# A change to a kernel

A Trainium2 kernel in Tile for eight cores. Each change is traced through the code before it is run; then its result is given, and at the end why.

## The kernel

This version passes the check below. Parts that the changes do not touch are left out, as marked.

~~~python
import numpy as np
import ml_dtypes
import concourse.bass as bass
import concourse.tile as tile
from concourse import mybir
from concourse.kernels.custom_comms.mesh import tile_mesh_allgather_device
F32 = mybir.dt.float32
F32R = mybir.dt.float32r
F16 = mybir.dt.float16
BF = mybir.dt.bfloat16
ALU = mybir.AluOpType
ACTF = mybir.ActivationFunctionType
AX = mybir.AxisListType
GROUPS = [list(range(8))]
T, D, NB = 2048, 128, 16
E = 16
# ... lines 17 to 44 left out
def rev(ap):
    dims = [list(d) for d in ap.ap]
    st, n = dims[-1]
    dims[-1] = [-st, n]
    return bass.AP(ap.tensor, ap.offset + st * (n - 1), dims)
def bc(ap, shape):
    return ap.to_broadcast(list(shape))
def exact(tc, I, out, tabs):
    nc = tc.nc
    V, S, PE, SP = nc.vector, nc.scalar, nc.tensor, nc.sync
    cf_d, csz_d, mk_d = tabs
    from contextlib import ExitStack
    with ExitStack() as es:
        cp = es.enter_context(tc.sbuf_pool(name="x_const", bufs=1))
        wk = es.enter_context(tc.sbuf_pool(name="x_work", bufs=1))
        pp = es.enter_context(tc.psum_pool(name="x_ps", bufs=1))
# ... lines 61 to 69 left out
        X = load(I["attn_a_x"][0, :, :].rearrange("(b p) c -> p b c", p=128), (128, NB, 128), "x")
# ... lines 71 to 76 left out
        SP.dma_start(out=tri[:], in_=mk_d[:, 0, 7, :])
        V.tensor_copy(out=trf[:], in_=tri[:])
# ... lines 79 to 81 left out
        V.tensor_scalar(out=band[:, 15, :], in0=ops[:, 0:128], scalar1=0.5, scalar2=-3.0e38, op0=ALU.is_lt, op1=ALU.mult)
# ... lines 83 to 86 left out
        V.tensor_reduce(out=ind[:], in_=idf[:].rearrange("p (h d) -> p h d", d=8), axis=AX.X, op=ALU.add)
        def sqrt_inv(o, v, bias, scale=1.0):
# ... lines 89 to 182 left out
        def ffn():
            with ExitStack() as st:
                fp = st.enter_context(tc.sbuf_pool(name="x_ffn", bufs=1))
                Wf = {}
                for nm in "qkvo":
                    Wf[nm] = fp.tile([128, E, 128], F32, name="x_W" + nm)
# ... lines 189 to 197 left out
                sg = fp.tile([128, E], F32, name="x_sg")
# ... lines 199 to 248 left out
                with tc.For_i(0, NB, 1) as b:
# ... lines 250 to 256 left out
                    V.tensor_copy(out=y[:].unsqueeze(1), in_=X[:, bass.ds(b, 1), :])
                    for e in range(E):
                        V.scalar_tensor_tensor(out=y[:], in0=mm(oT[:], Wf["o"][:, e, :], 128), scalar=rw[:, 0, e:e + 1], in1=y[:],
                                               op0=ALU.mult, op1=ALU.add)
                    V.tensor_copy(out=X[:, bass.ds(b, 1), :], in_=y[:].unsqueeze(1))
        ffn()
        with ExitStack() as st:
            sp_ = st.enter_context(tc.sbuf_pool(name="x_ssm", bufs=1))
            def ld(src, shape, name):
                t = sp_.tile(list(shape), F32, name="x_" + name)
                b_ = wk.tile(list(shape), BF, name="xb_" + name, tag="xb", bufs=2)
                SP.dma_start(out=b_[:], in_=src)
                V.tensor_copy(out=t[:], in_=b_[:])
                return t
            Wt = ld(I["attn_b_W_toP"][:, :], (128, 64), "toP")
            WF = ld(I["attn_b_W_F"][:, :], (128, 64), "WF")
            U = ld(I["attn_b_W_U"][:, :, :].rearrange("d p a -> d (p a)"), (128, 256), "U")
            Vv = ld(bc(I["attn_b_W_V"][:, :].flatten().unsqueeze(0), (128, 256)), (128, 256), "WV")
            lamW = ld(I["attn_b_W_lam"][:, :], (64, 64), "lamW")
            Bm = ld(I["attn_b_B_mat"][:, :], (64, 64), "Bm")
            Cm = ld(I["attn_b_C_mat"][:, :], (64, 64), "Cm")
            fP = ld(I["attn_b_W_fromP"][:, :], (64, 128), "fP")
            V.tensor_tensor(out=U[:], in0=U[:], in1=Vv[:], op=ALU.mult)
            us = sp_.tile([128, 64], F32, name="x_us")
            V.tensor_reduce(out=us[:], in_=U[:].rearrange("d (p a) -> d p a", a=4), axis=AX.X, op=ALU.add)
            V.tensor_tensor(out=Wt[:], in0=Wt[:], in1=us[:], op=ALU.add)
            car = sp_.tile([64, 1], F32, name="x_car")
            V.memset(car[:], 0.0)
            def sigm(src, name):
                g = wk.tile([64, 128], F32, name=name)
                V.tensor_scalar(out=g[:], in0=src, scalar1=-80.0, scalar2=None, op0=ALU.max)
                S.activation(out=g[:], in_=g[:], func=ACTF.Exp, scale=-1.0)
                V.tensor_scalar(out=g[:], in0=g[:], scalar1=1.0, scalar2=None, op0=ALU.add)
                V.reciprocal(out=g[:], in_=g[:])
                return g
            with tc.For_i(0, NB, 1) as b:
# ... lines 293 to 295 left out
                Fg = sigm(mm(WF[:], xnT[:], 128, 64), "x_Fg")
                lam = sigm(mm(lamW[:], Fg[:], 128, 64), "x_lam")
                s = wk.tile([64, 128], F32, name="x_s")
                V.tensor_tensor_scan(out=s[:], data0=lam[:], data1=mm(Bm[:], t[:], 128, 64), initial=car[:], op0=ALU.mult, op1=ALU.add)
                V.tensor_copy(out=car[:], in_=s[:, 127:128])
                V.tensor_tensor(out=t[:], in0=mm(Cm[:], s[:], 128, 64), in1=t[:], op=ALU.add)
                y = wk.tile([128, 128], F32, name="x_y3")
                V.tensor_tensor(out=y[:], in0=mm(t[:], fP[:], 128), in1=xb[:], op=ALU.add)
                V.tensor_copy(out=X[:, bass.ds(b, 1), :], in_=y[:].unsqueeze(1))
        ffn()
        Xb = cp.tile([128, NB, 128], BF, name="x_Xb")
        V.tensor_copy(out=Xb[:], in_=X[:])
        SP.dma_start(out=out[0, :, :].rearrange("(b p) c -> p b c", p=128), in_=Xb[:])
def kernel(tc, ins, outs):
    nc = tc.nc
    V, S, G, PE, SP = nc.vector, nc.scalar, nc.gpsimd, nc.tensor, nc.sync
    out = outs[0]
    I = {k.replace("L0_", ""): v for k, v in ins.items()}
# ... lines 314 to 319 left out
    gp = tc.sbuf_pool(name="good", bufs=1)
# ... lines 321 to 323 left out
    with es:
        cp = es.enter_context(tc.sbuf_pool(name="const", bufs=1))
        wk = es.enter_context(tc.sbuf_pool(name="work", bufs=2))
        one = es.enter_context(tc.sbuf_pool(name="one", bufs=1))
        pid = nc.partition_id()
        msA = es.enter_context(ExitStack())
        msA.enter_context(tc.manual_schedule(engines={mybir.EngineType.SP, mybir.EngineType.DVE, mybir.EngineType.PE, mybir.EngineType.Activation, mybir.EngineType.Pool}))
        xsrc = I["attn_a_x"][0, :, :].rearrange("(b p) c -> p b c", p=128)
        offs = (pid, 15 - pid)
        xo = cp.tile([128, 2, 128], BF, name="xo")
# ... lines 334 to 340 stand in the diff
        for i in range(4):
            SP.dma_start(out=x_sb[:, 4 * i:4 * i + 4, :], in_=xsrc[:, 4 * i:4 * i + 4, :])
        S.dma_start(out=Wraw[:, 20:148], in_=I["attn_a_Wq"][:, :])
# ... lines 344 to 350 stand in the diff
        for k in range(2):
            SP.dma_start(out=xo[:, k:k + 1, :], in_=xsrc[:, bass.ds(offs[k], 1), :])
        identf = identf_t[:]
        cenf = cp.tile([128, 128], F32, name="cenf")
        ident = cb[:, 0:128]
        cen = cb[:, 128:256]
        tri01 = cb[:, 256:384]
        Wo = cp.tile([128, 128], BF, name="Wo")
        sim = cp.tile([128, E], BF, name="sim")
        WU = cp.tile([128, 64, 4], BF, name="WU")
# ... lines 361 to 366 stand in the diff
            Wp[nm] = cp.tile([128, E, 128], BF, name="Wp_" + nm)
        def warmer(pool, tag="warm"):
            w = pool.tile([128, 512], F32, name="warm", tag=tag)
# ... lines 370 to 373 left out
        eps = cp.tile([128, 4], F32, name="eps")
        ones_b = cp.tile([128, 128], BF, name="ones_b")
# ... lines 376 to 381 left out
        V.memset(eps[:, 0:1], 1e-5)
        V.memset(eps[:, 1:2], 1e-12)
        V.memset(eps[:, 2:3], 1e-17)
        V.memset(eps[:, 3:4], 1.0)
        V.memset(ones_b[:], 1.0)
# ... lines 387 to 389 left out
        G.memset(VZ[:].bitcast(F32), 0.0)
        G.tensor_copy(out=VZ[:, 0:8, 16:17], in_=bc(ones_f[:, 0:1].unsqueeze(1), (128, 8, 1)))
        G.tensor_copy(out=VZ[:, 8:24, 33:34], in_=bc(ones_f[:, 0:1].unsqueeze(1), (128, 16, 1)))
# ... lines 393 to 396 left out
        pS = psA.enter_context(tc.psum_pool(name="pS", bufs=3))
        pO = psA.enter_context(tc.psum_pool(name="pO", bufs=1))
# ... lines 399 to 403 left out
        for dst, src in ((Wraw[:, 8:10], Wraw[:, 2:4]), (Wraw[:, 10:12], Wraw[:, 0:2]),
                         (wr3[:, :, 0:2], wq3[:, :, 2:4]), (wr3[:, :, 2:4], wq3[:, :, 0:2])):
            G.tensor_copy(out=dst, in_=src)
        bq3 = bia[:, 20:148].rearrange("p (h d) -> p h d", d=8)
        br3 = bia[:, 148:212].rearrange("p (h d) -> p h d", d=4)
        for dst, src in ((bia[:, 8:10], bia[:, 2:4]), (bia[:, 10:12], bia[:, 0:2]),
                         (br3[:, :, 0:2], bq3[:, :, 2:4]), (br3[:, :, 2:4], bq3[:, :, 0:2])):
            G.tensor_copy(out=dst, in_=src)
        G.memset(QT[64:128], 0.0)
        for i in range(4):
            xT_ps = pO.tile([128, 1024], BF, name="xT_ps%d" % i, tag="o%d" % i)
# ... lines 415 to 418 left out
            S.copy(out=xT[:, 4 * i:4 * i + 4, :], in_=xT_ps[:, 0:512].rearrange("p (b c) -> p b c", c=128))
            for j in range(4):
                V.bn_stats(out=st[:, 4 * i + j, :], in_=x_sb[:, 4 * i + j, :])
        S.copy(out=Wc[:], in_=Wc_ps[:, 0:212])
# ... lines 423 to 425 left out
        V.tensor_tensor(out=d1[:], in0=st[:, :, 1], in1=st[:, :, 4], op=ALU.subtract)
        V.tensor_tensor(out=d2[:], in0=st[:, :, 2], in1=st[:, :, 5], op=ALU.add)
        V.scalar_tensor_tensor(out=d1[:], in0=d1[:], scalar=32.0, in1=d1[:], op0=ALU.mult, op1=ALU.mult)
        V.tensor_tensor(out=d2[:], in0=d2[:], in1=d1[:], op=ALU.add)
        S.activation(out=d1[:], in_=d2[:], func=ACTF.Ln, scale=1.0 / 128.0, bias=eps[:, 0:1])
        S.activation(out=rz[:, 8:24], in_=d1[:], func=ACTF.Exp, scale=-0.5)
        S.activation(out=rz[:, 0:8], in_=rev(d1[:, 0:8]), func=ACTF.Exp, scale=-0.5)
        V.tensor_tensor(out=Wl[:], in0=Wc_ps[:, 0:212], in1=Wc[:], op=ALU.subtract)
        kv_ps = pS.tile([128, 512], F32, name="kv_ps", tag="S")
        kv3 = kv_ps[:, 0:480].rearrange("p (b c) -> p b c", c=20)
        for z in list(range(8, 24)) + list(range(8)):
# ... lines 437 to 446 stand in the diff
        q_ps = pO.tile([128, 512], F32, name="q_ps", tag="o1")
        for k in range(2):
            PE.matmul(q_ps[:, k * 192:(k + 1) * 192], lhsT=xTo[:, k, :], rhs=Wc[:, 20:212], start=True, stop=False)
            PE.matmul(q_ps[:, k * 192:(k + 1) * 192], lhsT=xTo[:, k, :], rhs=Wl[:, 20:212], start=False, stop=True)
        warm_up = warmer(pO, "o2")
        warm_up(5)
        kv = cp.tile([128, 24, 12], F32, name="kv")
# ... lines 454 to 462 stand in the diff
        Vw = cp.tile([128, 17, 34], F32R, name="Vw")
        kr = cp.tile([128, 24, 2, 4], F32, name="kr")
        V.tensor_tensor(out=kr[:, :, 0, :], in0=kv[:, :, 0:4], in1=csz[:, :, 0:4], op=ALU.mult)
        V.tensor_tensor(out=kr[:, :, 1, :], in0=kv[:, :, 8:12], in1=csz[:, :, 4:8], op=ALU.mult)
        V.tensor_tensor(out=kv[:, :, 0:4], in0=kr[:, :, 0, :], in1=kr[:, :, 1, :], op=ALU.add)
        for a, b, c in ((0, 8, 0), (8, 24, 24)):
            n = b - a
            V.tensor_copy(out=KZ[:, a:b, c:c + 16].rearrange("p s (r d) -> p s r d", d=8),
                          in_=bc(kv[:, a:b, 0:8].unsqueeze(2), (128, n, 2, 8)))
            V.tensor_tensor(out=KZ[:, a:b, c + 16:c + 24], in0=kv[:, a:b, 0:8], in1=KZ[:, a:b, c:c + 8], op=ALU.subtract)
        Kw = cp.tile([128, 18, 64], BF, name="Kw")
        G.memset(Kw[:, 17:18, :], 0.0)
        V.tensor_copy(out=Kw[:, 0:17, :], in_=KZ[:, bass.ds(7 - pid, 17), :])
        kt_ps = pS.tile([128, 1024], BF, name="kt_ps", tag="S")
        kt9_ps = pO.tile([128, 1024], BF, name="kt9_ps", tag="m")
# ... lines 478 to 480 left out
        for i in range(2):
            S.copy(out=KT[0:64, 9 * i:9 * i + 8, :], in_=kt3[64 * i:64 * i + 64, :, :])
        S.copy(out=KT[0:64, 8, :], in_=kt9_ps[0:64, 0:128])
        rso = cp.tile([128, 2], F32, name="rso")
        cso = cp.tile([128, 2, 8], F32, name="cso")
        for k in range(2):
            V.tensor_copy(out=rso[:, k:k + 1], in_=rz[:, bass.ds(offs[k] + 8, 1)])
# ... lines 488 to 494 stand in the diff
        qt = cp.tile([128, 2, 2, 16, 4], F32, name="qt")
        V.tensor_tensor(out=qt[:, 0], in0=q0[:, :, :, 0:4], in1=bc(cso[:, :, 0:4].unsqueeze(2), (128, 2, 16, 4)), op=ALU.mult)
        V.tensor_tensor(out=qt[:, 1], in0=qr0, in1=bc(cso[:, :, 4:8].unsqueeze(2), (128, 2, 16, 4)), op=ALU.mult)
        V.tensor_tensor(out=q0[:, :, :, 0:4], in0=qt[:, 0], in1=qt[:, 1], op=ALU.add)
        for k in range(2):
            c = 24 * k
            V.tensor_copy(out=QTOK[:, :, c:c + 8], in_=q0[:, k])
            G.tensor_copy(out=QTOK[:, :, c + 16:c + 24], in_=q0[:, k])
            V.tensor_tensor(out=QTOK[:, :, c + 8:c + 16], in0=q0[:, k], in1=QTOK[:, :, c:c + 8], op=ALU.subtract)
        G.tensor_copy(out=Vw[:], in_=VZ[:, bass.ds(7 - pid, 17), :])
        warm_up(5)
        QT3 = QT[:].rearrange("p (n c) -> p n c", c=128)
        for hf in range(2):
            qt_ps = pO.tile([128, 1024], BF, name="qt_ps%d" % hf, tag="o%d" % (3 * hf))
            qt3 = qt_ps[:].rearrange("p (g c) -> p g c", c=128)
            for g in range(4):
                PE.transpose(qt3[:, g, :], QTOK[:, 2 * (4 * hf + g):2 * (4 * hf + g) + 2, :].rearrange("p a b -> p (a b)"), ident)
# ... lines 512 to 524 stand in the diff
        SP.dma_start(out=Wo[:], in_=I["attn_a_Wo"][:, :])
        for nm in ("k", "v", "q", "o"):
            SP.dma_start(out=Wp[nm][:], in_=I["ffn_%s_proj" % nm][:, :, :].rearrange("e c h -> c e h"))
        SP.dma_start(out=mask[:], in_=mk_d[:, :, bass.ds(7 - pid, 8), :])
        scA = float(1.0 / np.sqrt(np.float32(8.0)))
        O_t = [pO.tile([128, 512], F32, name="O%d" % c, tag="o%d" % c) for c in range(4)]
# ... lines 531 to 538 left out
        sg = cp.tile([128, E], F32, name="sg")
        simf = cp.tile([128, E], F32, name="simf")
        sim2 = cp.tile([128, E], F32, name="sim2")
        simn = cp.tile([128, E], F32, name="simn")
        simc = cp.tile([128, E], F32, name="simc")
        Y = cp.tile([128, 64, 4], F32, name="Y")
        Weff = cp.tile([128, 64], F32, name="Weff")
# ... lines 546 to 552 stand in the diff
        identh = identh_t[:]
        big = cp.tile([128, 2, 8], F32, name="big")
# ... lines 555 to 562 stand in the diff
                s_ps = pS.tile([128, 512], F32, name="s_ps", tag="S")
                PE.matmul(s_ps[:], lhsT=KT[:, (s % 2) * 9 + s // 2, :], rhs=QT[:, c * 512:(c + 1) * 512], start=True, stop=True)
                P = wk.tile([128, 512], F32R, name="P", bufs=10)
                S.activation(out=P[:], in_=s_ps[:], func=ACTF.Exp, scale=scA)
                if s in (0, 16):
                    V.tensor_tensor(out=P[:].rearrange("p (a b) -> p a b", b=128), in0=P[:].bitcast(F32).rearrange("p (a b) -> p a b", b=128),
                                    in1=bc(tri01.unsqueeze(1), (128, 4, 128)), op=ALU.mult)
# ... lines 570 to 579 stand in the diff
                V.tensor_tensor(out=sim2[:], in0=simf[:], in1=simf[:], op=ALU.mult)
# ... lines 581 to 590 stand in the diff
                PE.matmul(ss_ps[:, 0:E], lhsT=ones_f[:], rhs=sim2[:], start=True, stop=True)
                S.activation(out=sim2[:], in_=ss_ps[:, 0:E], func=ACTF.Ln, bias=eps[:, 1:2])
                S.activation(out=sim2[:], in_=sim2[:], func=ACTF.Exp, scale=-0.5)
                G.tensor_tensor(out=simn[:], in0=simf[:], in1=sim2[:], op=ALU.mult)
# ... lines 595 to 614 stand in the diff
            (S.copy if c % 2 else V.tensor_copy)(out=oS[:, c * 512:(c + 1) * 512], in_=O_t[c][0:34, :])
        LA = cp.tile([128, 34], F32, name="LA")
        lA = LA[:, 0:32].rearrange("p (h k) -> p h k", k=2)
        rl = cp.tile([128, 16, 2], F32, name="rl")
# ... lines 619 to 621 left out
        for i in range(2):
            ot_ps = pS.tile([128, 512], F32, name="ot_ps", tag="S")
            ot3 = ot_ps[:].rearrange("p (h c) -> p h c", c=64)
            for g in range(8):
                PE.transpose(ot3[:, g, 0:34], oS[:, (8 * i + g) * 128:(8 * i + g + 1) * 128], identf[0:34, 0:34])
            ot4 = ot3[:, :, 0:34].rearrange("p h (k c) -> p h k c", k=2)
            hs = slice(8 * i, 8 * i + 8)
            V.tensor_copy(out=lA[:, hs], in_=ot4[:, :, :, 16])
            V.reciprocal(out=rl[:, hs], in_=lA[:, hs])
            V.tensor_tensor(out=oM[:, hs], in0=ot4[:, :, :, 0:16], in1=bc(rl[:, hs].unsqueeze(3), (128, 8, 2, 16)), op=ALU.mult)
        warm_up = warmer(pO, "m")
        warm_up(4)
        oM5 = oM[:].rearrange("p (i g) k c -> p i g k c", i=2)
        oN5 = oN[:].rearrange("p k (g i) d -> p k g i d", i=2)
        for k in range(2):
            for i in range(2):
                V.tensor_tensor(out=oN5[:, k, :, i], in0=oM5[:, i, :, k, 0:8], in1=oM5[:, i, :, k, 8:16], op=ALU.add)
            oT_ps = pO.tile([128, 512], F32, name="oT_ps%d" % k, tag="o%d" % k)
            PE.transpose(oT_ps[:, 0:128], oN[:, k].rearrange("p a b -> p (a b)"), identf)
            S.copy(out=oT[:, k * 128:(k + 1) * 128], in_=oT_ps[:, 0:128])
        warm_up(1)
        x1 = cp.tile([128, 2, 128], F32, name="x1")
        for k in range(2):
            pr_ps = pO.tile([128, 512], F32, name="pr_ps%d" % k, tag="o%d" % (2 + k))
            PE.matmul(pr_ps[:, 0:128], lhsT=oT[:, k * 128:(k + 1) * 128], rhs=Wof[:], start=True, stop=True)
            V.tensor_tensor(out=x1[:, k, :], in0=pr_ps[:, 0:128], in1=xob[:, k, :], op=ALU.add)
        warm_up(2)
# ... lines 649 to 651 left out
        def stats(xin, l2):
# ... lines 653 to 661 left out
            if l2:
                lnw = wk.tile([128, 2], F32, name="lnw")
                riv = wk.tile([128, 2], F32, name="riv")
                S.activation(out=lnw[:], in_=mv[:, :, 1], func=ACTF.Ln, scale=128.0, bias=eps[:, 2:3])
            S.activation(out=lnv[:], in_=mv[:, :, 1], func=ACTF.Ln, bias=eps[:, 0:1])
            if l2:
                S.activation(out=riv[:], in_=lnw[:], func=ACTF.Exp, scale=-0.5)
            S.activation(out=rs[:], in_=lnv[:], func=ACTF.Exp, scale=-0.5)
            return rs, riv, mv
        def ffn(xin, xout, L, M, li, after=None):
            st_ = ExitStack()
            with st_:
                st_.enter_context(tc.manual_schedule(engines=ENG))
                pp = st_.enter_context(tc.psum_pool(name="ffn_ps%d" % li, bufs=1))
                warm_up = warmer(pp)
                xrT = wk.tile([128, 256], F32, name="xrT")
                for k in range(2):
                    sl = slice(k * 128, (k + 1) * 128)
                    xr_ps = pp.tile([128, 512], F32, name="xr_ps%d" % k, tag="b%d" % k)
                    PE.transpose(xr_ps[:, 0:128], xin[:, k, :], identf)
                    S.copy(out=xrT[:, sl], in_=xr_ps[:, 0:128])
                warm_up(1)
# ... lines 684 to 691 stand in the diff
                                           op0=ALU.mult, op1=ALU.subtract)
                m8 = wk.tile([128, 2, 8], F32, name="m8")
                for k in range(2):
                    V.max(out=m8[:, k, :], in_=lg[:, k, :])
                npm = wk.tile([128, 2], F32, name="npm")
                V.tensor_scalar(out=npm[:], in0=m8[:, :, 0], scalar1=0.0, scalar2=-1.0, op0=ALU.max, op1=ALU.mult)
                V.tensor_copy(out=big[:, :, 0:2], in_=m8[:, :, 0:2])
# ... lines 699 to 704 stand in the diff
                for k in range(2):
                    V.match_replace(out=rep[:, k, :], in_to_replace=big[:, k, :], in_values=lg[:, k, :], imm_value=-3.0e38)
                tm = wk.tile([128, 2, 16], F32, name="tm")
                V.tensor_tensor(out=tm[:], in0=rep[:], in1=lg[:], op=ALU.not_equal)
                pe_ = wk.tile([128, 2, 16], F32, name="pe_")
                V.scalar_tensor_tensor(out=pe_[:], in0=lg[:], scalar=0.0, in1=ex[:], op0=ALU.is_gt, op1=ALU.mult)
                val = wk.tile([128, 2, 16], F32, name="val")
                sm = wk.tile([128, 2], F32, name="sm")
                for k in range(2):
                    V.scalar_tensor_tensor(out=val[:, k, :], in0=tm[:, k, :], scalar=ia[:, k:k + 1], in1=pe_[:, k, :],
                                           op0=ALU.mult, op1=ALU.add, accum_out=sm[:, k:k + 1])
                V.reciprocal(out=sm[:], in_=sm[:])
                rw = wk.tile([128, 2, 16], BF, name="rw")
                V.tensor_tensor(out=rw[:], in0=val[:], in1=bc(sm[:].unsqueeze(2), (128, 2, 16)), op=ALU.mult)
                rt_ps = pp.tile([128, 1024], BF, name="rt_ps", tag="b0")
# ... lines 720 to 723 left out
                xt_ps = pp.tile([128, 1024], F16, name="xt_ps", tag="b1")
                xtb = wk.tile([128, 256], F16, name="xtb")
                for k in range(2):
                    G.tensor_scalar(out=xn[:, k, :], in0=xin[:, k, :], scalar1=mv[:, k, 0:1], scalar2=rs[:, k:k + 1], op0=ALU.subtract, op1=ALU.mult)
                for k in range(2):
                    PE.transpose(xt_ps[:, k * 128:(k + 1) * 128], xn[:, k, :], identh)
                S.copy(out=xtb[:], in_=xt_ps[:, 0:256])
                RW = wk.tile([128, E, 256], F16, name="RW", bufs=1)
                xs = wk.tile([128, E, 256], F16, name="xs", bufs=1)
                k_ps = pp.tile([128, 512], F32, name="k_ps", tag="b2")
                v_ps = pp.tile([128, 512], F32, name="v_ps", tag="b0")
                q_ps = pp.tile([128, 512], F32, name="q_ps", tag="b1")
                kst = wk.tile([128, 256], F16, name="kst")
                vst = wk.tile([128, 2, 128], F16, name="vst")
                qst = wk.tile([128, 256], F16, name="qst")
                Kall = wk.tile([128, 8, 256], F16, name="Kall", bufs=1)
                Vall = wk.tile([128, 8, 2, 128], F16, name="Vall", bufs=1)
                rbs = {}
                def spread(g):
                    rb = pp.tile([128, 512], F32, name="rb", tag="rb", bufs=4)
                    for j in range(2):
                        PE.matmul(rb[:, j * 256:(j + 1) * 256], lhsT=bc(ident[:, 2 * g + j:2 * g + j + 1], (128, 128)), rhs=rwT[:],
                                  start=True, stop=True)
                    rbs[g] = rb[:].rearrange("p (a b) -> p a b", b=256)
                def keep(g):
                    S.copy(out=RW[:, 2 * g:2 * g + 2, :], in_=rbs[g])
                def scale(g, direct=False, eng=V):
                    gs = slice(2 * g, 2 * g + 2)
                    eng.tensor_tensor(out=xs[:, gs, :], in0=rbs[g] if direct else RW[:, gs, :],
                                      in1=bc(xtb[:].unsqueeze(1), (128, 2, 256)), op=ALU.mult)
# ... lines 754 to 762 left out
                scale(0)
                scale(1, eng=G)
                scale(3, True)
                scale(2)
# ... lines 767 to 773 left out
                scale(6, True)
                scale(7, True)
                scale(4)
                scale(5)
                for g in (3, 2, 1, 6, 7, 4, 5):
                    kproj(g)
                S.copy(out=kst[:], in_=k_ps[:, 0:256])
                tile_mesh_allgather_device(tc, Kall[:], kst[:], "R p f -> S p R f", replica_groups=GROUPS, stream="k")
                for e in range(E):
                    for k in range(2):
                        PE.matmul(v_ps[:, k * 128:(k + 1) * 128], lhsT=xs[:, e, k * 128:(k + 1) * 128], rhs=Wp["v"][:, e, :],
                                  start=(e == 0 and k == 0), stop=(e == E - 1), skip_group_check=True)
                V.tensor_copy(out=vst[:], in_=v_ps[:, 0:256].rearrange("p (a b) -> p a b", b=128))
                for g in (6, 7):
                    S.copy(out=RW[:, 2 * g:2 * g + 2, :], in_=rbs[g])
                tile_mesh_allgather_device(tc, Vall[:], vst[:], "R p b f -> S p R b f", replica_groups=GROUPS, stream="v")
                for e in range(E):
                    PE.matmul(q_ps[:, 0:256], lhsT=Wp["q"][:, e, :], rhs=xs[:, e, :], start=(e == 0), stop=(e == E - 1))
                S.copy(out=qst[:], in_=q_ps[:, 0:256])
            st_ = ExitStack()
            with st_:
                st_.enter_context(tc.manual_schedule(engines=ENG))
                pp = st_.enter_context(tc.psum_pool(name="ffa_ps%d" % li, bufs=1))
                PA = wk.tile([128, 8, 256], BF, name="PA", bufs=1)
                PB = wk.tile([128, 8, 128], BF, name="PB", bufs=1)
# ... lines 799 to 804 stand in the diff
                    for j in range(2):
                        R = 2 * g + j
                        PE.matmul(sa3[:, j, :], lhsT=Kall[:, R, 0:128], rhs=qst[:], start=(j == 0), stop=True, skip_group_check=True)
                    S.activation(out=PA[:, 2 * g:2 * g + 2, :], in_=sa3, func=ACTF.Exp, scale=scF)
                    V.tensor_tensor(out=PA[:, 2 * g:2 * g + 2, 0:128], in0=PA[:, 2 * g:2 * g + 2, 0:128], in1=mask[:, 0, 2 * g:2 * g + 2, :], op=ALU.mult)
                for g in range(2):
                    sb = pp.tile([128, 512], F32, name="sb", tag="sb%d" % g)
                    sb3 = sb[:].rearrange("p (a b) -> p a b", b=128)
                    for j in range(4):
                        R = 4 * g + j
                        PE.matmul(sb3[:, j, :], lhsT=Kall[:, R, 128:256], rhs=qst[:, 128:256], start=(j == 0), stop=True, skip_group_check=True)
                    S.activation(out=PB[:, 4 * g:4 * g + 4, :], in_=sb3, func=ACTF.Exp, scale=scF)
                    V.tensor_tensor(out=PB[:, 4 * g:4 * g + 4, :], in0=PB[:, 4 * g:4 * g + 4, :], in1=mask[:, 1, 4 * g:4 * g + 4, :], op=ALU.mult)
                for R in range(8):
                    PE.matmul(o_ps[:, 0:256], lhsT=Vall[:, R, 0, :], rhs=PA[:, R, :], start=(R == 0), stop=False, skip_group_check=True)
                aoT = wk.tile([128, 256], BF, name="aoT")
                S.copy(out=aoT[:, 0:128], in_=o_ps[:, 0:128])
                for R in range(8):
                    PE.matmul(o_ps[:, 128:256], lhsT=Vall[:, R, 1, :], rhs=PB[:, R, :], start=False, stop=(R == 7), skip_group_check=True)
                S.copy(out=aoT[:, 128:256], in_=o_ps[:, 128:256])
                for R in range(8):
                    PE.matmul(l_ps[:, 0:1], lhsT=PA[:, R, 0:128], rhs=ones_b[:, 0:1], start=(R == 0), stop=(R == 7), skip_group_check=True)
                    PE.matmul(l_ps[:, 1:2], lhsT=PA[:, R, 128:256], rhs=ones_b[:, 0:1], start=False, stop=False, skip_group_check=True)
                    PE.matmul(l_ps[:, 1:2], lhsT=PB[:, R, :], rhs=ones_b[:, 0:1], start=False, stop=(R == 7), skip_group_check=True)
                as_ = wk.tile([128, E, 256], BF, name="as_", bufs=1)
                y_ps = [pp.tile([128, 512], F32, name="y_ps%d" % k, tag="sa%d" % k) for k in range(2)]
                rlf = wk.tile([128, 2], F32, name="rlf")
                for k in range(2):
                    sl = slice(k * 128, (k + 1) * 128)
                    for g in range(4):
                        es_ = slice(4 * g, 4 * g + 4)
                        (G if g == 3 else V).tensor_tensor(out=as_[:, es_, sl], in0=RW[:, es_, sl], in1=bc(aoT[:, sl].unsqueeze(1), (128, 4, 128)), op=ALU.mult)
                        for e in range(4 * g, 4 * g + 4):
# ... lines 838 to 846 stand in the diff
                    V.scalar_tensor_tensor(out=xout[:, k, :], in0=y_ps[k][:, 0:128], scalar=rlf[:, k:k + 1],
                                           in1=xin[:, k, :], op0=ALU.mult, op1=ALU.add)
        x2 = cp.tile([128, 2, 128], F32, name="x2")
        L1 = LA[:, 32:34]
        L2 = cp.tile([128, 2], F32, name="L2")
# ... lines 852 to 857 stand in the diff
            st_.enter_context(tc.manual_schedule(engines=ENG))
            pp = st_.enter_context(tc.psum_pool(name="ssm_ps", bufs=1))
            rs, _, mv = stats(x2, False)
            xn = wk.tile([128, 2, 128], F32, name="xnb")
            warm_up = warmer(pp)
            warm_up(9)
            xt = wk.tile([128, 256], F32, name="xts")
            F_ps = pp.tile([128, 512], F32, name="F_ps", tag="F")
            u_ps = pp.tile([128, 512], F32, name="u_ps", tag="u")
            for k in range(2):
                sl = slice(k * 128, (k + 1) * 128)
                V.tensor_scalar(out=xn[:, k, :], in0=x2[:, k, :], scalar1=mv[:, k, 0:1], scalar2=rs[:, k:k + 1], op0=ALU.subtract, op1=ALU.mult)
# ... lines 870 to 935 stand in the diff
                V.tensor_reduce(out=x4g[:, 256:257], in_=num[:], axis=AX.X, op=ALU.add)
        ffn(x3, x4, L2[:], M2, 2, finish_range)
        fing = cp.tile([128, 8, 258], BF, name="fing")
        tile_mesh_allgather_device(tc, fing[:], x4g[:], "R p f -> S p R f", replica_groups=GROUPS, stream="k")
# ... lines 940 to 945 left out
        hi = bass.AP(hi.tensor, hi.offset + st * (n - 1), d)
        SP.dma_start(out=ov[:, 0:8, :], in_=fin[:, :, 0, :])
        S.dma_start(out=ov[:, 8:16, :], in_=hi)
        with tc.psum_pool(name="cnt_ps", bufs=1) as pp:
            c8 = cp.tile([128, 1], F32, name="c8")
            V.tensor_reduce(out=c8[:], in_=fing[:, :, 256], axis=AX.X, op=ALU.add)
            c_ps = pp.tile([1, 512], F32, name="c_ps")
# ... lines 953 to 955 left out
    with tc.If(good < 42 * 1024):
        exact(tc, I, out, (cf_d, csz_d, mk_d))
    gp.__exit__(None, None, None)
~~~

## The check

Each version is built for the chip and then run in the instruction-level simulator with its race detector on. The run must end, and the outputs must be finite and agree with the reference within bounds. A version can fail by a data race, a semaphore race, a deadlock, NaN or inf, wrong values, a read of memory that it has not written, or a refusal by the build. The simulator fills memory that was never written with NaN and refuses most reads of bytes that still belong to an earlier tile. Tile gives a tile its slot at its first write; tiles of one tag take their slots in the order in which the code first writes them, while other ready work may be reordered; a deadlock over slots is found when the kernel is built.

## Change 1, to the kernel above

~~~diff
--- before.py
+++ after.py
@@ -334,7 +334,7 @@
         x_sb = cp.tile([128, NB, 128], BF, name="x_sb")
         cb = cp.tile([128, 384], BF, name="cb")
         Wraw = cp.tile([128, 212], BF, name="Wraw")
-        bia = cp.tile([1, 356], BF, name="bia")
+        bia = cp.tile([128, 356], BF, name="bia")
         csz = cp.tile([128, 24, 8], F32, name="csz")
         identf_t = cp.tile([128, 128], F32, name="identf")
         S.dma_start(out=cb[:], in_=cb_d[:, :])
@@ -344,7 +344,7 @@
         S.dma_start(out=Wraw[:, 0:8], in_=I["attn_a_Wk"][:, :])
         S.dma_start(out=Wraw[:, 12:20], in_=I["attn_a_Wv"][:, :])
         for nm, a, b in (("attn_a_bk", 0, 8), ("attn_a_bv", 12, 20), ("attn_a_bq", 20, 148)):
-            SP.dma_start(out=bia[:, a:b], in_=I[nm][:].unsqueeze(0))
+            SP.dma_start(out=bia[:, a:b], in_=bc(I[nm][:].unsqueeze(0), (128, b - a)))
         SP.dma_start(out=csz[:], in_=csz_d[:, :, :])
         S.preload_act_table_set("natural_log_exp_and_others")
         SP.dma_start(out=identf_t[:], in_=cf_d[:, :])
@@ -361,6 +361,8 @@
         WV = cp.tile([128, 256], BF, name="WV")
         WtF = cp.tile([128, 128], BF, name="WtF")
         W64 = cp.tile([64, 64 + 64 + 64 + 128], BF, name="W64")
+        lamB = cp.tile([128, 128], BF, name="lamB")
+        G.memset(lamB[:], 0.0)
         mask = cp.tile([128, 2, 8, 128], BF, name="mask")
         Wp = {}
         for nm in ("q", "k", "v", "o"):
@@ -437,10 +439,6 @@
             b = 7 - z if z < 8 else z - 8
             PE.matmul(kv3[:, z, 0:20], lhsT=xT[:, b, :], rhs=Wc[:, 0:20], start=True, stop=False)
             PE.matmul(kv3[:, z, 0:20], lhsT=xT[:, b, :], rhs=Wl[:, 0:20], start=False, stop=True)
-        bi_ps = pO.tile([128, 512], F32, name="bi_ps", tag="o0")
-        PE.matmul(bi_ps[:, 0:212], lhsT=ones_b[0:1, :], rhs=bia[:, 0:212], start=True, stop=True)
-        bib = cp.tile([128, 356], F32, name="bib")
-        S.copy(out=bib[:, 0:212], in_=bi_ps[:, 0:212])
         xTo = cp.tile([128, 2, 128], BF, name="xTo")
         for k in range(2):
             V.tensor_copy(out=xTo[:, k:k + 1, :], in_=xT[:, bass.ds(offs[k], 1), :])
@@ -454,9 +452,9 @@
         vz = cp.tile([128, 24, 8], F32, name="vz")
         V.tensor_tensor(out=kv[:], in0=kv3[:, :, 0:12], in1=bc(rz[:].unsqueeze(2), (128, 24, 12)), op=ALU.mult)
         S.copy(out=vz[:], in_=kv3[:, :, 12:20])
-        V.tensor_tensor(out=kv[:], in0=kv[:], in1=bc(bib[:, 0:12].unsqueeze(1), (128, 24, 12)), op=ALU.add)
+        V.tensor_tensor(out=kv[:], in0=kv[:], in1=bc(bia[:, 0:12].unsqueeze(1), (128, 24, 12)), op=ALU.add)
         G.tensor_tensor(out=vz[:], in0=vz[:], in1=bc(rz[:].unsqueeze(2), (128, 24, 8)), op=ALU.mult)
-        G.tensor_tensor(out=vz[:], in0=vz[:], in1=bc(bib[:, 12:20].unsqueeze(1), (128, 24, 8)), op=ALU.add)
+        G.tensor_tensor(out=vz[:], in0=vz[:], in1=bc(bia[:, 12:20].unsqueeze(1), (128, 24, 8)), op=ALU.add)
         for a, b, c in ((0, 8, 0), (8, 24, 17)):
             G.tensor_copy(out=VZ[:, a:b, c:c + 8], in_=vz[:, a:b, :])
             G.tensor_tensor(out=VZ[:, a:b, c + 8:c + 16], in0=vz[:, a:b, :], in1=VZ[:, a:b, c:c + 8].bitcast(F32), op=ALU.subtract)
@@ -488,7 +486,7 @@
             V.tensor_copy(out=cso[:, k:k + 1, :], in_=csz[:, bass.ds(offs[k] + 8, 1), :])
         qn = cp.tile([128, 2, 192], F32, name="qn")
         for k in range(2):
-            V.scalar_tensor_tensor(out=qn[:, k, :], in0=q_ps[:, k * 192:(k + 1) * 192], scalar=rso[:, k:k + 1], in1=bib[:, 20:212],
+            V.scalar_tensor_tensor(out=qn[:, k, :], in0=q_ps[:, k * 192:(k + 1) * 192], scalar=rso[:, k:k + 1], in1=bia[:, 20:212],
                                    op0=ALU.mult, op1=ALU.add)
         q0 = qn[:, :, 0:128].rearrange("p k (h d) -> p k h d", d=8)
         qr0 = qn[:, :, 128:192].rearrange("p k (h d) -> p k h d", d=4)
@@ -512,13 +510,14 @@
             for i in range(2):
                 (S.copy if hf else V.tensor_copy)(out=QT3[0:64, 8 * i + 4 * hf:8 * i + 4 * hf + 4, :], in_=qt3[64 * i:64 * i + 64, 0:4, :])
         for nm, a, b in (("attn_a_bo", 212, 340), ("ffn_gates", 340, 356)):
-            SP.dma_start(out=bia[:, a:b], in_=I[nm][:].unsqueeze(0))
+            SP.dma_start(out=bia[:, a:b], in_=bc(I[nm][:].unsqueeze(0), (128, b - a)))
         SP.dma_start(out=sim[:], in_=I["ffn_sim_matrix"][:, :])
         SP.dma_start(out=WU[:], in_=I["attn_b_W_U"][:, :, :])
         SP.dma_start(out=WV[:], in_=bc(I["attn_b_W_V"][:, :].flatten().unsqueeze(0), (128, 256)))
         SP.dma_start(out=WtF[:, 0:64], in_=I["attn_b_W_toP"][:, :])
         SP.dma_start(out=WtF[:, 64:128], in_=I["attn_b_W_F"][:, :])
-        SP.dma_start(out=W64[:, 0:64], in_=I["attn_b_W_lam"][:, :])
+        for k in range(2):
+            SP.dma_start(out=lamB[64 * k:64 * k + 64, 64 * k:64 * k + 64], in_=I["attn_b_W_lam"][:, :])
         SP.dma_start(out=W64[:, 64:128], in_=I["attn_b_B_mat"][:, :])
         SP.dma_start(out=W64[:, 128:192], in_=I["attn_b_C_mat"][:, :])
         SP.dma_start(out=W64[:, 192:320], in_=I["attn_b_W_fromP"][:, :])
@@ -546,7 +545,10 @@
         W64f = cp.tile([64, 320], F32, name="W64f")
         WuF = cp.tile([128, 128], F32, name="WuF")
         Wtf = cp.tile([128, 128], F32, name="Wtf")
-        WCF = cp.tile([64, 128], F32, name="WCF")
+        WCF = cp.tile([128, 128], F32, name="WCF")
+        lamF = cp.tile([128, 128], F32, name="lamF")
+        sel = cp.tile([128, 2, 64], F32, name="sel")
+        WT = cp.tile([64, 192], F32, name="WT")
         Wof = cp.tile([128, 128], F32, name="Wof")
         xob = cp.tile([128, 2, 128], F32, name="xob")
         identh_t = cp.tile([128, 128], F16, name="identh")
@@ -555,8 +557,9 @@
         G.memset(big[:], 3.0e38)
         rwT = cp.tile([128, 256], BF, name="rwT")
         G.memset(rwT[:], 0.0)
-        zz = cp.tile([64, 128], F32, name="zz")
+        zz = cp.tile([128, 128], F32, name="zz")
         G.memset(zz[:], 0.0)
+        G.tensor_copy(out=sel[:], in_=bc(identf[:, 0:64].unsqueeze(1), (128, 2, 64)))
         G.tensor_scalar(out=cenf[:], in0=identf, scalar1=-1.0 / 128.0, scalar2=None, op0=ALU.add)
         for s in order:
             for c in (0, 2, 1, 3):
@@ -570,10 +573,7 @@
                 pend.append((P, s, c))
                 flush(6)
             if s == 4:
-                bo_ps = pO.tile([128, 512], F32, name="bo_ps", tag="m")
-                PE.matmul(bo_ps[:, 0:144], lhsT=ones_b[0:1, :], rhs=bia[:, 212:356], start=True, stop=True)
-                V.tensor_copy(out=bib[:, 212:356], in_=bo_ps[:, 0:144])
-                S.activation(out=sg[:], in_=bib[:, 340:356], func=ACTF.Exp, scale=-1.0)
+                S.activation(out=sg[:], in_=bia[:, 340:356], func=ACTF.Exp, scale=-1.0)
                 V.tensor_scalar(out=sg[:], in0=sg[:], scalar1=1.0, scalar2=None, op0=ALU.add)
                 V.reciprocal(out=sg[:], in_=sg[:])
                 V.tensor_copy(out=simf[:], in_=sim[:])
@@ -581,10 +581,11 @@
                 V.tensor_tensor(out=Y[:], in0=WU[:], in1=WV[:].rearrange("p (a b) -> p a b", b=4), op=ALU.mult)
                 V.tensor_reduce(out=Weff[:], in_=Y[:], axis=AX.X, op=ALU.add)
                 V.tensor_tensor(out=Weff[:], in0=Weff[:], in1=WtF[:, 0:64], op=ALU.add)
-                V.tensor_copy(out=W64f[:], in_=W64[:])
+                V.tensor_copy(out=W64f[:, 64:320], in_=W64[:, 64:320])
+                V.tensor_copy(out=lamF[:], in_=lamB[:])
                 V.tensor_copy(out=WuF[:, 64:128], in_=WtF[:, 64:128])
                 V.tensor_copy(out=Wof[:], in_=Wo[:])
-                V.tensor_tensor(out=xob[:], in0=xo[:], in1=bc(bib[:, 212:340].unsqueeze(1), (128, 2, 128)), op=ALU.add)
+                V.tensor_tensor(out=xob[:], in0=xo[:], in1=bc(bia[:, 212:340].unsqueeze(1), (128, 2, 128)), op=ALU.add)
                 V.tensor_copy(out=identh, in_=ident)
             if s == 7:
                 ss_ps = pO.tile([128, 512], F32, name="ss_ps", tag="m")
@@ -595,20 +596,6 @@
             if s == 9:
                 PE.matmul(ss_ps[:, 64:64 + E], lhsT=cenf[:], rhs=simn[:], start=True, stop=True)
                 V.tensor_copy(out=simc[:], in_=ss_ps[:, 64:64 + E])
-            if s == 10:
-                wt_ps = pO.tile([128, 512], F32, name="wt_ps", tag="m")
-                PE.transpose(wt_ps[0:64, 0:128], Weff[:], identf)
-                PE.transpose(wt_ps[0:64, 128:192], W64f[:, 128:192], identf[0:64, 0:64])
-                WT = cp.tile([64, 192], F32, name="WT")
-                V.tensor_copy(out=WT[:], in_=wt_ps[0:64, 0:192])
-            if s == 12:
-                wf_ps = pO.tile([128, 512], F32, name="wf_ps", tag="m")
-                PE.matmul(wf_ps[:, 0:64], lhsT=WT[:, 0:128], rhs=W64f[:, 64:128], start=True, stop=True)
-                PE.matmul(wf_ps[:, 64:192], lhsT=WT[:, 0:128], rhs=W64f[:, 192:320], start=True, stop=True)
-                PE.matmul(wf_ps[0:64, 192:320], lhsT=WT[:, 128:192], rhs=W64f[:, 192:320], start=True, stop=True)
-                V.tensor_copy(out=WuF[:, 0:64], in_=wf_ps[:, 0:64])
-                V.tensor_copy(out=Wtf[:], in_=wf_ps[:, 64:192])
-                V.tensor_copy(out=WCF[:], in_=wf_ps[0:64, 192:320])
         flush(0)
         oS = cp.tile([34, 2048], F32, name="oS")
         for c in range(4):
@@ -684,8 +671,20 @@
                 lg_ps = pp.tile([128, 512], F32, name="lg_ps", tag="b2")
                 for k in range(2):
                     PE.matmul(lg_ps[:, k * 16:(k + 1) * 16], lhsT=xrT[:, k * 128:(k + 1) * 128], rhs=simc[:], start=True, stop=True)
-                warm_up(9 if li == 1 else 6)
+                if li == 1:
+                    wt_ps = pp.tile([128, 512], F32, name="wt_ps", tag="rb", bufs=4)
+                    PE.transpose(wt_ps[0:64, 0:128], Weff[:], identf)
+                    PE.transpose(wt_ps[0:64, 128:192], W64f[:, 128:192], identf[0:64, 0:64])
+                warm_up(2 if li == 1 else 6)
                 rs, riv, mv = stats(xin, True)
+                if li == 1:
+                    S.copy(out=WT[:], in_=wt_ps[0:64, 0:192])
+                    wf_ps = pp.tile([128, 512], F32, name="wf_ps", tag="rb", bufs=4)
+                    PE.matmul(wf_ps[:, 0:64], lhsT=WT[:, 0:128], rhs=W64f[:, 64:128], start=True, stop=True)
+                    PE.matmul(wf_ps[:, 64:192], lhsT=WT[:, 0:128], rhs=W64f[:, 192:320], start=True, stop=True)
+                    for k in range(2):
+                        PE.matmul(wf_ps[64 * k:64 * k + 64, 192:320], lhsT=WT[:, 128:192], rhs=W64f[:, 192:320], start=True, stop=True)
+                    warm_up(3)
                 lg = wk.tile([128, 2, 16], F32, name="lg")
                 for k in range(2):
                     V.scalar_tensor_tensor(out=lg[:, k, :], in0=lg_ps[:, k * 16:(k + 1) * 16], scalar=riv[:, k:k + 1], in1=sg[:],
@@ -699,6 +698,10 @@
                 ex = wk.tile([128, 2, 16], F32, name="ex")
                 for k in range(2):
                     S.activation(out=ex[:, k, :], in_=lg[:, k, :], func=ACTF.Exp, bias=npm[:, k:k + 1])
+                if li == 1:
+                    S.copy(out=WuF[:, 0:64], in_=wf_ps[:, 0:64])
+                    S.copy(out=Wtf[:], in_=wf_ps[:, 64:192])
+                    S.copy(out=WCF[:], in_=wf_ps[:, 192:320])
                 ia = wk.tile([128, 2], F32, name="ia")
                 V.tensor_scalar(out=ia[:], in0=m8[:, :, 0], scalar1=0.0, scalar2=None, op0=ALU.is_le)
                 rep = wk.tile([128, 2, 16], F32, name="rep")
@@ -799,6 +802,9 @@
                 scF = float(1.0 / np.sqrt(128.0))
                 o_ps = pp.tile([128, 512], F32, name="o_ps", tag="o")
                 l_ps = pp.tile([128, 512], F32, name="l_ps", tag="l")
+                V.tensor_reduce(out=M[:, 0:1], in_=kst[:], axis=AX.X, op=ALU.max, apply_absolute_value=True)
+                V.tensor_reduce(out=M[:, 1:2], in_=qst[:], axis=AX.X, op=ALU.max, apply_absolute_value=True)
+                V.tensor_reduce(out=M[:, 2:3], in_=vst[:].rearrange("p a b -> p (a b)"), axis=AX.X, op=ALU.max, apply_absolute_value=True)
                 for g in range(4):
                     sa = pp.tile([128, 512], F32, name="sa", tag="sa%d" % g)
                     sa3 = sa[:].rearrange("p (a b) -> p a b", b=256)
@@ -838,9 +844,6 @@
                             PE.matmul(y_ps[k][:, 0:128], lhsT=as_[:, e, sl], rhs=Wp["o"][:, e, :], start=(e == 0), stop=(e == E - 1))
                 V.tensor_copy(out=L, in_=l_ps[:, 0:2])
                 V.reciprocal(out=rlf[:], in_=L)
-                V.tensor_reduce(out=M[:, 0:1], in_=kst[:], axis=AX.X, op=ALU.max, apply_absolute_value=True)
-                V.tensor_reduce(out=M[:, 1:2], in_=qst[:], axis=AX.X, op=ALU.max, apply_absolute_value=True)
-                V.tensor_reduce(out=M[:, 2:3], in_=vst[:].rearrange("p a b -> p (a b)"), axis=AX.X, op=ALU.max, apply_absolute_value=True)
                 if after is not None:
                     after()
                 for k in range(2):
@@ -852,6 +855,13 @@
         M1 = cp.tile([128, 3], F32, name="M1")
         M2 = cp.tile([128, 3], F32, name="M2")
         ffn(x1, x2, L1, M1, 1)
+        num = cp.tile([128, 4], F32, name="num")
+        def in_range(L, M, n, a):
+            t = wk.tile([128, n], F32, name="rg%d" % a)
+            V.tensor_scalar(out=t[:], in0=L, scalar1=2.0 ** -90, scalar2=None, op0=ALU.is_gt)
+            V.scalar_tensor_tensor(out=t[:], in0=L, scalar=2.0 ** 90, in1=t[:], op0=ALU.is_lt, op1=ALU.mult, accum_out=num[:, a:a + 1])
+            t2 = wk.tile([128, 3], F32, name="rm%d" % a)
+            V.tensor_scalar(out=t2[:], in0=M, scalar1=6.0e4, scalar2=0.0, op0=ALU.is_lt, op1=ALU.add, accum_out=num[:, a + 1:a + 2])
         x3 = cp.tile([128, 2, 128], F32, name="x3")
         st_ = ExitStack()
         with st_:
@@ -870,66 +880,58 @@
                 xt_ps = pp.tile([128, 512], F32, name="xts_ps%d" % k, tag="a%d" % k)
                 PE.transpose(xt_ps[:, 0:128], xn[:, k, :], identf)
                 (V.tensor_copy if k else S.copy)(out=xt[:, sl], in_=xt_ps[:, 0:128])
-            PE.matmul(F_ps[0:64, 0:256], lhsT=WuF[:, 64:128], rhs=xt[:], start=True, stop=True)
-            PE.matmul(u_ps[0:64, 0:256], lhsT=WuF[:, 0:64], rhs=xt[:], start=True, stop=True)
+            for k in range(2):
+                PE.matmul(F_ps[64 * k:64 * k + 64, 0:128], lhsT=WuF[:, 64:128], rhs=xt[:, k * 128:(k + 1) * 128], start=True, stop=True)
+            for k in range(2):
+                PE.matmul(u_ps[64 * k:64 * k + 64, 0:128], lhsT=WuF[:, 0:64], rhs=xt[:, k * 128:(k + 1) * 128], start=True, stop=True)
             warm_up(3)
-            h_ps = pp.tile([128, 512], F32, name="h_ps", tag="h")
+            h_ps = [pp.tile([128, 512], F32, name="h_ps%d" % k, tag="h%d" % k) for k in range(2)]
             def sigm(out, z, nm_):
-                t = wk.tile([64, 256], F32, name=nm_)
+                t = wk.tile([128, 128], F32, name=nm_)
                 S.activation(out=t[:], in_=z, func=ACTF.Exp, scale=-1.0)
-                S.activation(out=t[:], in_=t[:], func=ACTF.Ln, bias=eps[0:64, 3:4])
+                S.activation(out=t[:], in_=t[:], func=ACTF.Ln, bias=eps[:, 3:4])
                 S.activation(out=out, in_=t[:], func=ACTF.Exp, scale=-1.0)
-            Fg = wk.tile([64, 256], F32, name="Fg")
-            sigm(Fg[:], F_ps[0:64, 0:256], "f1")
+            Fg = wk.tile([128, 128], F32, name="Fg")
+            sigm(Fg[:], F_ps[:, 0:128], "f1")
             z_ps = pp.tile([128, 512], F32, name="z_ps", tag="F")
-            PE.matmul(z_ps[0:64, 0:256], lhsT=W64f[:, 0:64], rhs=Fg[:], start=True, stop=True)
-            PE.matmul(h_ps[:, 0:128], lhsT=xt[:, 0:128], rhs=Wtf[:], start=True, stop=False, skip_group_check=True)
-            PE.matmul(h_ps[:, 128:256], lhsT=xt[:, 128:256], rhs=Wtf[:], start=False, stop=False, skip_group_check=True)
-            warm_up(9)
-            lam = wk.tile([64, 256], F32, name="lam")
-            sigm(lam[:], z_ps[0:64, 0:256], "f2")
-            PS = wk.tile([64, 2, 256], F32, name="PS")
-            ends = wk.tile([64, 2, 2], F32, name="ends")
+            PE.matmul(z_ps[:, 0:128], lhsT=lamF[:], rhs=Fg[:], start=True, stop=True)
+            PE.matmul(h_ps[0][:, 0:128], lhsT=xt[:, 0:128], rhs=Wtf[:], start=True, stop=False, skip_group_check=True)
+            PE.matmul(h_ps[1][:, 0:128], lhsT=xt[:, 128:256], rhs=Wtf[:], start=True, stop=False, skip_group_check=True)
+            warm_up(6)
+            lam = wk.tile([128, 128], F32, name="lam")
+            sigm(lam[:], z_ps[:, 0:128], "f2")
+            PS = wk.tile([128, 2, 128], F32, name="PS")
+            ends = wk.tile([128, 2], F32, name="ends")
+            V.tensor_tensor_scan(out=PS[:, 0, :], data0=lam[:], data1=zz[:], initial=1.0, op0=ALU.mult, op1=ALU.add)
+            V.tensor_tensor_scan(out=PS[:, 1, :], data0=lam[:], data1=u_ps[:, 0:128], initial=0.0, op0=ALU.mult, op1=ALU.add)
+            V.tensor_copy(out=ends[:], in_=PS[:, :, 127])
+            eall = wk.tile([128, 8, 2], F32, name="eall")
+            tile_mesh_allgather_device(tc, eall[:], ends[:], "R p f -> S p R f", replica_groups=GROUPS, stream="k")
             for k in range(2):
-                sli = slice(k * 128, (k + 1) * 128)
-                V.tensor_tensor_scan(out=PS[:, 0, sli], data0=lam[:, sli], data1=zz[:], initial=1.0, op0=ALU.mult, op1=ALU.add)
+                PE.matmul(h_ps[k][:, 0:128], lhsT=PS[64 * k:64 * k + 64, 1, :], rhs=WCF[64 * k:64 * k + 64, :], start=False, stop=False, skip_group_check=True)
+            warm_up(7)
+            in_range(LA[:], M1[:], 34, 0)
+            pz = wk.tile([128, 2, 16], F32, name="pz")
+            V.memset(pz[0:64, :, 8:16], 0.0)
+            car = wk.tile([128, 17], F32, name="car")
+            V.memset(car[:, 0:1], 0.0)
+            V.tensor_copy(out=pz[64:128, :, 8:16], in_=rev(eall[64:128].rearrange("p r a -> p a r")))
+            e_ps = pp.tile([128, 512], F32, name="e_ps", tag="a0")
+            PE.matmul(e_ps[:, 0:16], lhsT=sel[:].rearrange("p a b -> p (a b)"), rhs=eall[:].rearrange("p r a -> p (r a)"), start=True, stop=True)
+            V.tensor_copy(out=pz[:, :, 0:8], in_=e_ps[:, 0:16].rearrange("p (r a) -> p a r", a=2))
+            V.tensor_tensor_scan(out=car[:, 1:17], data0=pz[:, 0, :], data1=pz[:, 1, :], initial=0.0, op0=ALU.mult, op1=ALU.add)
+            co = wk.tile([128, 1], F32, name="co")
             for k in range(2):
-                sli = slice(k * 128, (k + 1) * 128)
-                V.tensor_tensor_scan(out=PS[:, 1, sli], data0=lam[:, sli], data1=u_ps[0:64, sli], initial=0.0, op0=ALU.mult, op1=ALU.add)
-            V.tensor_copy(out=ends[:], in_=PS[:].rearrange("p a (k t) -> p k a t", t=128)[:, :, :, 127])
+                V.tensor_copy(out=co[64 * k:64 * k + 64, :], in_=car[64 * k:64 * k + 64, bass.ds(offs[k], 1)])
+            cb2 = wk.tile([128, 128], F32, name="cb2")
+            V.tensor_scalar(out=cb2[:], in0=PS[:, 0, :], scalar1=co[:], scalar2=None, op0=ALU.mult)
             for k in range(2):
-                PE.matmul(h_ps[:, k * 128:(k + 1) * 128], lhsT=PS[:, 1, k * 128:(k + 1) * 128], rhs=WCF[:], start=False, stop=False, skip_group_check=True)
-            warm_up(7)
-            eall = wk.tile([64, 8, 4], F32, name="eall")
-            tile_mesh_allgather_device(tc, eall[:], ends[:].rearrange("p a b -> p (a b)"), "R p f -> S p R f", replica_groups=GROUPS, stream="k")
-            pz = wk.tile([64, 2, 16], F32, name="pz")
-            e3 = eall[:].rearrange("p r (k a) -> p k a r", a=2)
-            V.tensor_copy(out=pz[:, :, 0:8], in_=e3[:, 0])
-            V.tensor_copy(out=pz[:, :, 8:16], in_=rev(e3[:, 1]))
-            car = wk.tile([64, 17], F32, name="car")
-            V.memset(car[:, 0:1], 0.0)
-            V.tensor_tensor_scan(out=car[:, 1:17], data0=pz[:, 0, :], data1=pz[:, 1, :], initial=0.0, op0=ALU.mult, op1=ALU.add)
-            co = wk.tile([64, 2], F32, name="co")
-            V.tensor_copy(out=co[:, 0:1], in_=car[:, bass.ds(pid, 1)])
-            V.tensor_copy(out=co[:, 1:2], in_=car[:, bass.ds(15 - pid, 1)])
-            cb2 = wk.tile([64, 256], F32, name="cb2")
+                PE.matmul(h_ps[k][:, 0:128], lhsT=cb2[64 * k:64 * k + 64, :], rhs=WCF[64 * k:64 * k + 64, :], start=False, stop=True, skip_group_check=True)
             for k in range(2):
-                sli = slice(k * 128, (k + 1) * 128)
-                V.tensor_scalar(out=cb2[:, sli], in0=PS[:, 0, sli], scalar1=co[:, k:k + 1], scalar2=None, op0=ALU.mult)
-                PE.matmul(h_ps[:, sli], lhsT=cb2[:, sli], rhs=WCF[:], start=False, stop=True, skip_group_check=True)
-            for k in range(2):
-                V.tensor_tensor(out=x3[:, k, :], in0=h_ps[:, k * 128:(k + 1) * 128], in1=x2[:, k, :], op=ALU.add)
+                V.tensor_tensor(out=x3[:, k, :], in0=h_ps[k][:, 0:128], in1=x2[:, k, :], op=ALU.add)
         x4g = cp.tile([128, 258], BF, name="x4g")
         V.memset(x4g[:, 257:258], 0.0)
         x4 = x4g[:, 0:256].rearrange("p (k c) -> p k c", c=128)
-        num = cp.tile([128, 4], F32, name="num")
-        def in_range(L, M, n, a):
-            t = wk.tile([128, n], F32, name="rg%d" % a)
-            V.tensor_scalar(out=t[:], in0=L, scalar1=2.0 ** -90, scalar2=None, op0=ALU.is_gt)
-            V.scalar_tensor_tensor(out=t[:], in0=L, scalar=2.0 ** 90, in1=t[:], op0=ALU.is_lt, op1=ALU.mult, accum_out=num[:, a:a + 1])
-            t2 = wk.tile([128, 3], F32, name="rm%d" % a)
-            V.tensor_scalar(out=t2[:], in0=M, scalar1=6.0e4, scalar2=0.0, op0=ALU.is_lt, op1=ALU.add, accum_out=num[:, a + 1:a + 2])
-        in_range(LA[:], M1[:], 34, 0)
         def finish_range():
             in_range(L2[:], M2[:], 2, 2)
             with nc.allow_low_precision("a count of at most 42"):
~~~

### Trace

1. Hunks in diff order.
   - `bia` becomes `[128, 356]`, filled by partition-broadcast DMAs.
   - `lamB` `[128,128]` BF is added and zeroed by G. DMAs later fill two 64x64 diagonal blocks.
   - `bi_ps` (tag "o0"), `bo_ps` (tag "m") and `bib` go. Their readers take `bia`.
   - `WCF` and `zz` grow to 128 partitions. `lamF`, `sel` and `WT` are declared in `cp`, and G fills `sel`.
   - `wt_ps`/`wf_ps` leave tag "m" for tag "rb" in `ffn` with `li == 1`.
   - The three `M` reductions move up to before the score loop.
   - `num`/`in_range` move before the SSM block, and the call for `LA` moves into it.
   - The SSM packs the two blocks on partitions 0-63 and 64-127. `h_ps` splits into tags "h0" and "h1", `e_ps` takes "a0", and the gather carries `[128,2]`.

2. Bias path. `bc(I[nm][:].unsqueeze(0), (128, b - a))` repeats only the source, and each destination element is named once. Columns 0:8, 12:20 and 20:148 come from DMA, 8:12 and 148:212 from the G copies, and 212:356 from the later DMAs. So `bia[:, 0:12]`, `[:, 12:20]`, `[:, 20:212]`, `[:, 340:356]` and `[:, 212:340]` each have a writer on all 128 partitions. The old product with ones gave the same BF values. In the `qn` line, one input is PSUM (`q_ps`) and one SBUF, so the rule of one PSUM tensor input holds. G sees only SBUF.

3. Removed PSUM tiles. Tag "o0" now runs `xT_ps0`, `qt_ps0`, and "m" runs `kt9_ps`, `ss_ps`, `warm`. `ss_ps` is read last at `s == 9`. Among the waits that left are PE on `bia` and S/V on `bi_ps`/`bo_ps`. Tile traces fresh edges from the DMAs to the new readers of `bia`, so nothing loses its order.

4. `lamB`: could the DMA overtake the memset? Both touch the same tile, so the SP DMA gets a wait on G. `lamB[64k+i, 64k+j] = W_lam[i,j]`, with zeros elsewhere. `W64[:, 0:64]` is no longer written. Is it read? `V.tensor_copy(out=W64f[:, 64:320], in_=W64[:, 64:320])` skips it, and the remaining uses of `W64f` are 64:128, 128:192 and 192:320. No NaN enters here.

5. `sel`: `identf[:, 0:64]` repeated twice gives `sel[p, j, m] = 1` only for `p == m < 64`. As `lhsT` of 128x128 it makes output row `64j+m` equal `eall[m]`, so the first block's ends are copied onto both halves. G reads `identf_t` after its DMA.

6. `wt_ps`/`wf_ps` in `ffn`. The pool has tags warm, b0, b1, b2 (one bank each) and rb with 4, so 8 banks. The new tiles share rb's shape and `bufs=4`, so there is no growth. For `li == 1`: `wt_ps` takes one slot, `wf_ps` another, then the `rb` tiles follow.
   Could this be a cycle? PE order is lg matmuls, two transposes, warm, then wf, which waits for `S.copy(out=WT[:]...)`. That copy waits for the transposes and for the stats activations ahead of it on S, which need only V's statistics of `xin`. The three S copies out of `wf_ps` wait for PE's wf matmuls; before them on S stand the `ex` activations, which need V's `lg` and `npm`, neither waiting on wf. A later `spread` needing these slots waits on S copies already ahead in S's queue. The chain is acyclic. The exact `spread` order is partly left out, but both tiles have their last readers before it.

7. Contents of `wf_ps`: columns 0:64, 64:192, 192:320 total 320 fp32, inside 512. The last region is written twice, to partitions 0-63 and 64-127, both with K=64 from partition 0, so the row tile is the same and the column tiles are 0 and 64. Each `start=True` clears bits but not data, and no group here accumulates across instructions, so all columns survive. `WCF[64k:64k+64]` holds C·fromP in both halves.

8. `M` reductions: `kst`, `vst`, `qst` are written in the preceding block, and `M1`/`M2` are persistent. V waits for S's `qst` copy, which PE and V do not feed back into. `in_range(LA[:], M1[:], 34, 0)` runs after `V.tensor_copy(out=L, ...)` has filled `LA[:, 32:34]` and after columns 0:32. `num[:, 0:2]` is written once there.

9. SSM banks: warm, F, u, a0, a1, h0, h1 make 7 of 8. `F_ps[64k:64k+64, 0:128]` has K=128 and M=64, outputs starting at 0 and 64, in different quadrants. The second `start` therefore does not disturb the first. S then reads all 128 partitions. `z_ps` reuses F after the Exp read of `F_ps`. `lamF` gives W_lam·Fg per half.

10. Scans: `PS[:, 0, :]` and `PS[:, 1, :]` now hold one 128-token block per half, initial 1.0 and 0.0. `lam` and `zz` both start at partition 0, so the different-quadrant hazard does not arise. `ends = PS[:, :, 127]` is `[128, 2]`, (product, sum), matching `eall` `[128, 8, 2]`.

11. Carry. `pz[0:64, :, 8:16] = 0`; `pz[64:128, :, 8:16]` is `eall` reversed over ranks. At slot 8+j the rank is 7-j, whose second block is 15-(7-j) = 8+j. `rev` keeps the AP's own offset, including partition 64, and adds 2*7 elements. `e_ps` fills slots 0:8 on all partitions. So all of `pz` is written before the 16-step scan. `car[:, 0]` is memset, `car[:, 1:17]` scanned. For k=0, `car[0:64, pid]` uses index 0 to 7, which needs only slots 0:7. For k=1, `car[64:128, 15-pid]` uses 8 to 15, which needs slots 0 to 14. For pid 0: 0 and 15; pid 3: 3 and 12; pid 7: 7 and 8. All match the block numbers. Both sides of the `co` copy start at the same partition.

12. `h_ps` row tiles. The K=64 matmuls for k=0 use rows 0-63, those for k=1 rows 64-127. The Trainium skill says different row tiles must not write one bank together. Here k=0 writes only `h_ps[0]` and k=1 only `h_ps[1]`, through `tag="h%d" % k`. The earlier K=128 write in `h_ps[1]` spans those same rows, and the skill says matmuls start and complete in program order. Each bank has one `start=True`, then adds; a shared bank would have needed the old single start, but separate banks need two, and have them. `lhsT` and `rhs` both start at `64k`.

13. `e_ps` takes "a0" after `xts_ps0` was copied by S. No bank is shared by two live tiles. SBUF shrinks: `bib` (1424 B) leaves, `lamB`, `lamF` and `sel` add 1280 B, and several work tiles halve.

14. Forecast: no step ended in a failure. The riskiest new access is the row-tiled accumulation at partition 64, closed by the `h_ps` list with one tag per `k`. Next is the reversed read at partition 64, closed by `ap.offset + st * (n - 1)`. How the left-out `spread` lines and the gather helper treat the new shapes stays unseen. The version is expected to pass.

Verdict before the run: it passes the check (chance of passing: 82 in 100).

### Result

The version passed the check.

## Why change 1 passed

A near version failed with a data race:

~~~text
concourse.bass_interp.WorkerRaceCondition: Worker process crashed during simulation: 1 (exit code 1), 2 (exit code 1), 3 (exit code 1), 4 (exit code 1), 5 (exit code 1), 6 (exit code 1), 7 (exit code 1), 8 (exit code 1)
[cut]
~~~

From that version to this one:

~~~diff
--- before.py
+++ after.py
@@ -886,5 +886,5 @@
                 PE.matmul(u_ps[64 * k:64 * k + 64, 0:128], lhsT=WuF[:, 0:64], rhs=xt[:, k * 128:(k + 1) * 128], start=True, stop=True)
             warm_up(3)
-            h_ps = pp.tile([128, 512], F32, name="h_ps", tag="h")
+            h_ps = [pp.tile([128, 512], F32, name="h_ps%d" % k, tag="h%d" % k) for k in range(2)]
             def sigm(out, z, nm_):
                 t = wk.tile([128, 128], F32, name=nm_)
@@ -896,6 +896,6 @@
             z_ps = pp.tile([128, 512], F32, name="z_ps", tag="F")
             PE.matmul(z_ps[:, 0:128], lhsT=lamF[:], rhs=Fg[:], start=True, stop=True)
-            PE.matmul(h_ps[:, 0:128], lhsT=xt[:, 0:128], rhs=Wtf[:], start=True, stop=False, skip_group_check=True)
-            PE.matmul(h_ps[:, 128:256], lhsT=xt[:, 128:256], rhs=Wtf[:], start=False, stop=False, skip_group_check=True)
+            PE.matmul(h_ps[0][:, 0:128], lhsT=xt[:, 0:128], rhs=Wtf[:], start=True, stop=False, skip_group_check=True)
+            PE.matmul(h_ps[1][:, 0:128], lhsT=xt[:, 128:256], rhs=Wtf[:], start=True, stop=False, skip_group_check=True)
             warm_up(6)
             lam = wk.tile([128, 128], F32, name="lam")
@@ -909,5 +909,5 @@
             tile_mesh_allgather_device(tc, eall[:], ends[:], "R p f -> S p R f", replica_groups=GROUPS, stream="k")
             for k in range(2):
-                PE.matmul(h_ps[:, k * 128:(k + 1) * 128], lhsT=PS[64 * k:64 * k + 64, 1, :], rhs=WCF[64 * k:64 * k + 64, :], start=False, stop=False, skip_group_check=True)
+                PE.matmul(h_ps[k][:, 0:128], lhsT=PS[64 * k:64 * k + 64, 1, :], rhs=WCF[64 * k:64 * k + 64, :], start=False, stop=False, skip_group_check=True)
             warm_up(7)
             in_range(LA[:], M1[:], 34, 0)
@@ -927,7 +927,7 @@
             V.tensor_scalar(out=cb2[:], in0=PS[:, 0, :], scalar1=co[:], scalar2=None, op0=ALU.mult)
             for k in range(2):
-                PE.matmul(h_ps[:, k * 128:(k + 1) * 128], lhsT=cb2[64 * k:64 * k + 64, :], rhs=WCF[64 * k:64 * k + 64, :], start=False, stop=True, skip_group_check=True)
+                PE.matmul(h_ps[k][:, 0:128], lhsT=cb2[64 * k:64 * k + 64, :], rhs=WCF[64 * k:64 * k + 64, :], start=False, stop=True, skip_group_check=True)
             for k in range(2):
-                V.tensor_tensor(out=x3[:, k, :], in0=h_ps[:, k * 128:(k + 1) * 128], in1=x2[:, k, :], op=ALU.add)
+                V.tensor_tensor(out=x3[:, k, :], in0=h_ps[k][:, 0:128], in1=x2[:, k, :], op=ALU.add)
         x4g = cp.tile([128, 258], BF, name="x4g")
         V.memset(x4g[:, 257:258], 0.0)
~~~

The change packs the two SSM blocks on partitions 0-63 and 64-127. The `WCF` matmuls then contract over 64 rows: `lhsT=PS[64 * k:64 * k + 64, 1, :]` uses array rows 0-63 for k = 0 and 64-127 for k = 1. Both write all 128 output partitions.

The rule is on the Trainium skill's PSUM page: different row tiles may not write one PSUM bank at the same time, and software must keep them apart. Queue order does not do that.

The line that keeps it right is `h_ps = [pp.tile([128, 512], F32, name="h_ps%d" % k, tag="h%d" % k) for k in range(2)]`. Each row tile gets its own tile, so its own bank. Each bank then needs its own opening matmul, and both `Wtf` matmuls have `start=True`.

The near version had one `h_ps` tile, one bank, with the blocks in columns 0:128 and 128:256. Disjoint columns do not help, since the collision is per bank and quadrant. All eight workers stop with `WorkerRaceCondition`. The message names no pair; likely it is the k = 0 and k = 1 `PS` matmuls, with the `cb2` pair behind them the same. Only these lines differ between the two versions.

The trace in hindsight. The forecast was right. Step 12 decided it: it named the shared bank between row tiles and closed it with the two tags, which is what the near run shows.

Step 3 is false where it says "Tag "o0" now runs `xT_ps0`, `qt_ps0`": `O0` and `oT_ps0` take that tag afterwards, four printed tiles in all. Its conclusion stands. Step 8 is too broad where it says that PE and V do not feed back into S's `qst` copy: PE's `q_ps` matmuls feed it, from `xs` that V and G write. Those writes come before the reductions, so its conclusion stands too.

The other numbers recount: 7 SSM banks, 8 in `ffn`, 1424 against 1280 bytes, offset 14 in `rev`.

The pass settles, for the checker, step 6's doubt over `spread`, partly resting on left-out lines, and the gather helper's shapes in step 14. The 128-row write followed by a 64-row write in one bank, in step 12, is clean in the simulator; on a chip it is not run.

To carry over. When a change splits a contraction over partition halves, check whether the 64-row matmuls that start at different rows write one PSUM bank and quadrant with no PE wait or drain between them: one cure is to give each row tile its own bank, and then each new bank its own `start=True`.
